# A change to a kernel

A Trainium2 kernel in raw Bass. Each change is traced through the code before it is run; then its result is given, and at the end why.

## The inputs

From the reference program:

~~~python
kernel_name = 'mk_vit_tower_d1_tok_img1024_r4_4554fd'
~~~

The reference program's inputs, by name, type and shape:

~~~text
x: float32 [16, 5, 128, 128]
L0_tok_W: float32 [320, 256]
L0_tok_gamma: float32 [256]
L0_attn_Wq: float32 [256, 1024]
L0_attn_Wk: float32 [256, 1024]
L0_attn_Wv: float32 [256, 1024]
L0_attn_Wg: float32 [256, 1024]
L0_attn_Wa: float32 [256, 16]
L0_attn_ba: float32 [16]
L0_attn_Wo: float32 [1024, 256]
L0_attn_gn_w: float32 [1024]
L0_attn_gn_b: float32 [1024]
L0_ffn_w_router: float32 [256, 8]
L0_ffn_w1: float32 [8, 256, 1024]
L0_ffn_b1: float32 [8, 1024]
L0_ffn_w2: float32 [8, 1024, 256]
L0_ffn_b2: float32 [8, 256]
~~~

## The kernel

This version passes the check below. Parts that the changes do not touch are left out, as marked.

~~~python
from contextlib import ExitStack
import numpy as np
import concourse.bass as bass
from concourse import mybir
F32 = mybir.dt.float32
F32R = mybir.dt.float32r
BF16 = mybir.dt.bfloat16
I32 = mybir.dt.int32
U32 = mybir.dt.uint32
ALU = mybir.AluOpType
ACT = mybir.ActivationFunctionType
AX = mybir.AxisListType
P = 128
B = 16
S = 256
NS = S // P
C, PATCH, SIDE = 5, 8, 128
FEAT = C * PATCH * PATCH
KT = FEAT // P
KREM = FEAT - KT * P
E = 256
EC = E // P
H, D = 16, 64
DI = H * D
NP = DI // P
PQ = NP // 2
X = 8
HID = 1024
HC = HID // P
TOPK = 2
T = B * S
EPS = 1e-5
BLK = 512
BS = BLK // P
CAP = T + BLK
NBLK = T // BLK
HB = 4
NT = (T * TOPK + X * (BLK - 1)) // BLK
LW = S + P
def vit_layer(nc, xT, w_tok, gamma, wq, wk, wv, wg, wa, ba, wo, gn_w, gn_b,
              w_router, w1, b1, w2, b2,
              ident_d, upper_d, ones_d, strict_d, half_d, sel_d, mask_d, iota_d, blk_d, tri8_d, til_d, out):
    with ExitStack() as ctx:
        def sb(name, shape, dt=F32):
            return ctx.enter_context(nc.sbuf_tensor(name, shape, dt))
        def sem(name):
            return ctx.enter_context(nc.semaphore(name))
        h_d = nc.dram_tensor("h_scratch", (B, P, NS * E), F32).ap()
        h2_d = nc.dram_tensor("h2_scratch", (B, P, NS * E), F32).ap()
        lists_d = nc.dram_tensor("expert_rows", (X * CAP, E), F32).ap()
        y_d = nc.dram_tensor("expert_out", (NT * BLK, E), F32).ap()
# ... lines 52 to 76 left out
        xe_sp = [big_r[:, 16384 + j * 1024:16384 + (j + 1) * 1024].rearrange("p (k n) -> p k n", k=EC) for j in range(2)]
        y_sp = [sb(f"y_sp{j}", [P, NP, S], F32R) for j in range(2)]
        xn_sp = [sb(f"xn_sp{j}", [P, EC, S], F32R) for j in range(2)]
        xt_sp = [sb(f"xt_sp{j}", [P, KT + 1, S], F32R) for j in range(2)]
        wt_sp = [sb(f"wt_sp{j}", [P, KT + 1, E], F32R) for j in range(2)]
        xt_f = sb("xt_f", [P, KT + 1, S])
        big_f = sb("big_f", [P, 8192])
        stage_w = [big_f[:, i * 2048:(i + 1) * 2048] for i in range(2)]
        wt_f = big_f[:, 4096:4864].rearrange("p (k n) -> p k n", k=KT + 1)
        sel_f = big_f[0:2 * H, 4864:4864 + H]
        mask_f = big_f[:, 5120:5120 + 2 * P]
        tg = [big_f[:, i * 2048:(i + 1) * 2048].rearrange("p (k n) -> p k n", k=NP) for i in range(2)]
        osb = [big_f[:, 4096 + i * 2048:4096 + (i + 1) * 2048].rearrange("p (k n) -> p k n", k=NP) for i in range(2)]
        w1_f = [big_f[:, i * 2048:(i + 1) * 2048] for i in range(2)]
        w2_f = [big_f[:, 4096 + i * 2048:4096 + (i + 1) * 2048] for i in range(2)]
        mid_f = sb("mid_f", [P, 5120])
        v_sb = mid_f[:, 0:2048].rearrange("p (s n) -> p s n", s=NS)
        yf = mid_f[:, 2048:4096].rearrange("p (k n) -> p k n", k=NP)
        rows_f = [mid_f[:, i * 1024:(i + 1) * 1024].rearrange("p (s n) -> p s n", s=BS) for i in range(2)]
        gel = [mid_f[:, 2048 + i * 512:2048 + (i + 1) * 512] for i in range(2)]
        yo = [mid_f[:, 3072 + i * 1024:3072 + (i + 1) * 1024].rearrange("p (s n) -> p s n", s=BS) for i in range(2)]
        qk_s = [sb(f"qk_s{i}", [P, 2 * S]) for i in range(2)]
        tq = sb("tq", [P, 2 * S])
        dec = [sb(f"dec{i}", [P, LW]) for i in range(2)]
        att = [sb(f"att{i}", [P, LW]) for i in range(2)]
        h1 = sb("h1", [P, NS, E])
        xn1 = sb("xn1", [P, NS, E])
        xs = sb("xs", [P, EC * S])
        hb = sb("hb", [P, NS * E])
        h2 = sb("h2", [P, NS, E])
        xn2 = sb("xn2", [P, NS, E])
        xn2T = sb("xn2T", [P, EC, S])
        cumR = sb("cumR", [2 * H, LW], F32R)
        ccs = sb("ccs", [P, NS, 2 * H])
        ncum = sb("ncum", [P, NS, H])
        zb = sb("zb", [P, NS * H])
        za = sb("za", [P, NS * H])
        ze = sb("ze", [P, NS * H])
        zl = sb("zl", [P, NS * H])
        zm = sb("zm", [P, NS * H])
        la = sb("la", [P, NS, H])
        st = sb("st", [P, NS, 6])
        mv = sb("mv", [P, NS, 2])
        rs = sb("rs", [P, NS, 1])
        mhalf = sb("mhalf", [P, NP])
        st1 = sb("st1", [P, NS, 6])
        mv1 = sb("mv1", [P, NS, 2])
        st1u = sb("st1u", [P, NS, 6])
        mv1u = sb("mv1u", [P, NS, 2])
        rs1 = sb("rs1", [P, 2, NS])
        gst = sb("gst", [P, 6])
        gmv = sb("gmv", [P, NP, 2])
        gm = sb("gm", [P, NP])
        gd = sb("gd", [P, NP])
        gt = sb("gt", [P, NP])
        gr = sb("gr", [P, NP])
        gsc = sb("gsc", [P, NP])
        gbi = sb("gbi", [P, NP])
        lg = sb("lg", [P, NS, X])
        top = sb("top", [P, NS, X])
        topi = sb("topi", [P, NS, X], U32)
        tope = sb("tope", [P, NS, X])
        ntop = sb("ntop", [P, NS, 1])
        tsum = sb("tsum", [P, NS, 1])
        trec = sb("trec", [P, NS, 1])
        idxf = sb("idxf", [P, NS, TOPK])
        pick = sb("pick", [P, NS, TOPK, X])
        both = sb("both", [P, NS, X])
        rank = sb("rank", [P, NS, X])
        rsel = sb("rsel", [P, NS * TOPK])
        junk = sb("junk", [P, X])
        taken = sb("taken", [P, X])
        slot = sb("slot", [P, NS * TOPK], U32)
        slots_all = sb("slots_all", [P, B, NS * TOPK], U32)
        w_all = sb("w_all", [P, B, NS * TOPK])
        iob = sb("iob", [P, X * NBLK])
        tri8 = sb("tri8", [P, X * X])
        til = sb("til", [P, NT * X])
        tmp64 = sb("tmp64", [P, X, X])
        nb = sb("nb", [P, X])
        cb = sb("cb", [P, X])
        cmp = sb("cmp", [P, NT, X])
        cmn = sb("cmn", [P, NT, X])
        te = sb("te", [P, NT])
        tst = sb("tst", [P, NT])
        tva = sb("tva", [P, NT])
        tr0 = sb("tr0", [P, NT])
        dlt = sb("dlt", [P, X])
        idx_all = sb("idx_all", [P, B, NS * TOPK])
        onx = hb[:, :].rearrange("p (n a) -> p n a", a=X)
        dsel = sb("dsel", [P, B * NS * TOPK])
        yrow = sb("yrow", [P, B * NS * TOPK], U32)
        tab = sb("tab", [P, 2 * NT], I32)
        padf = sb("padf", [P, X])
        padi = sb("padi", [P, X], I32)
        zeros = sb("zeros", [P, E])
        b1_sb = [sb(f"b1_{i}", [P, HC]) for i in range(2)]
        b2_sb = [tq[:, i * E:(i + 1) * E] for i in range(2)]
        NG = 3
        ga, gb, hf, f1, f2 = ([mid_f[:, (5 * i + j) * E:(5 * i + j + 1) * E] for i in range(NG)] for j in range(5))
        bank = [ctx.enter_context(nc.psum_tensor(f"bank{i}", [P, 512], F32)) for i in range(8)]
        names = """
        passed mh_done c_in c_sel c_selr c_maskb ws_in0 ws_in1 ws_hi ws_lo wt_in wt_hi wt_lo g_in
        xt_in xt_hi xt_lo tok_ps s1_st s1_mv s1_u s1_v1 s1_st2 s1_mv2 s1_ve s1_rs s1_h s1_xn
        s1_tps s1_xnT s1_aps s1_z b_ve gv_done h_out
        sp_abs sp_e sp_l sp_m sp_la gnh
        xs_in xh_done xl_done cum_ps cc_hi cc_lo ncum_done ct_ps ct_copied v_ps v_act v_dve
        qk_ps g_ps tq_done tg_done silu_done d_ps exp_done s_ps mult_done o_ps o_done gst_done gmv_done
        gn1_ps gn_step gt2_done gn2_ps gr_done yn_done yf_done yh_done yl_done
        wo_ps hb_in h2_done h2_out b_st b_mv b_rs b_xn x2_ps x2_done lg_ps lg_done top_done topi_done ntop_done
        tope_done trec_done wall_done idxf_done pick_done both_done rk_ps rank_done taken_done rsel_done
        slot_done slotc_done scat
        tb zero_done pad_out
        row_in0 row_in1 w1_in0 w1_in1 w2_in0 w2_in1 b_in0 b_in1 xe_ps xe_hi xe_lo w1_hi w1_lo w2_hi w2_lo
        hid_ps gel_done gh_done gl_done y_ps y_done y_out0 y_out1
        ga_in0 ga_in1 ga_in2 hf_in0 hf_in1 hf_in2 f1_done f2_done o_out0 o_out1 o_out2
        """.split()
        M = {n: sem(n) for n in names}
        block = ctx.enter_context(nc.Block())
        def three(part_w, part_x):
            return [(part_w[0], part_x[0]), (part_w[0], part_x[1]), (part_w[1], part_x[0])]
        def f32(ap):
            return ap.bitcast(F32)
        def plain(eng):
            eng.sem_inc(M["passed"])
        W_ATT = [wq, wk, wv, wg]
        w_parts = wsp + [wo_sp]
        @block.sync
        def _(sp):
            for dst, src in ((ident[:, :], ident_d), (gammaB[:, :], gamma.rearrange("(a n) -> a n", a=1).broadcast_to([P, E])),
                             (baB[:, :], ba.rearrange("(a n) -> a n", a=1).broadcast_to([P, H])),
                             (wa_sb[:, :, :], wa.rearrange("(k p) n -> p k n", p=P))):
                sp.dma_start(dst, src).then_inc(M["c_in"], 16)
            sp.dma_start(wt_f[:, 0:KT, :], w_tok[0:KT * P, :].rearrange("(k p) n -> p k n", p=P)).then_inc(M["wt_in"], 16)
            sp.dma_start(wt_f[0:KREM, KT, :], w_tok[KT * P:FEAT, :]).then_inc(M["wt_in"], 16)
            def load_patches(n):
                sp.wait_ge(M["xt_lo"], 2 * n)
                src = xT[:, bass.ds(n * S, S)]
                sp.dma_start(xt_f[:, 0:KT, :], src[0:KT * P, :].rearrange("(k p) n -> p k n", p=P)).then_inc(M["xt_in"], 16)
                sp.dma_start(xt_f[0:KREM, KT, :], src[KT * P:FEAT, :]).then_inc(M["xt_in"], 16)
            def store_h(n):
                sp.wait_ge(M["s1_h"], NS * (n + 1))
                sp.dma_start(h_d[bass.ds(n, 1), :, :].rearrange("a p n -> (a p) n"),
                             h1[:, :, :].rearrange("p s n -> p (s n)")).then_inc(M["h_out"], 16)
            def load_h(b):
                sp.wait_ge(M["h_out"], 16 * (b + 1))
                sp.wait_ge(M["h2_done"], b)
                sp.dma_start(hb[:, :], h_d[bass.ds(b, 1), :, :].rearrange("a p n -> (a p) n")).then_inc(M["hb_in"], 16)
            def store_h2(b):
                sp.wait_ge(M["h2_done"], b + 1)
                sp.dma_start(h2_d[bass.ds(b, 1), :, :].rearrange("a p n -> (a p) n"),
                             h2[:, :, :].rearrange("p s n -> p (s n)")).then_inc(M["h2_out"], 16)
            load_patches(0)
            for i, w in enumerate(W_ATT + [wo]):
                if i >= 2:
                    sp.wait_ge(M["ws_lo"], i - 1)
                sp.dma_start(stage_w[i % 2].rearrange("p (k n) -> p k n", k=EC if i < 4 else NP),
                             w.rearrange("(k p) n -> p k n", p=P)).then_inc(M[f"ws_in{i % 2}"], 16)
            load_patches(1)
            store_h(0)
            load_patches(2)
            store_h(1)
            load_h(0)
            with sp.Fori(1, B - 2) as b:
                load_patches(b + 2)
                store_h(b + 1)
                store_h2(b - 1)
                load_h(b)
            store_h(B - 1)
            for b in range(B - 2, B):
                store_h2(b - 1)
                load_h(b)
            store_h2(B - 1)
            sp.wait_ge(M["tb"], 19)
            sp.wait_ge(M["zero_done"], 1)
            for e in range(X):
                first = sp.value_load(padi[0:1, e:e + 1], min_val=e * CAP, max_val=e * CAP + T)
                sp.dma_start(lists_d[bass.ds(first, BLK), :].rearrange("(s p) n -> p s n", p=P),
                             zeros[:, :].rearrange("p (a n) -> p a n", a=1).broadcast_to([P, BS, E])).then_inc(M["pad_out"], 16)
            sp.wait_ge(M["pad_out"], 16 * X)
            sp.wait_ge(M["scat"], 16 * NS * TOPK * B)
            def load_weights(i, par, n):
                e = sp.value_load(tab[0:1, bass.ds(i, 1)], min_val=0, max_val=X - 1)
                r = sp.value_load(tab[0:1, bass.ds(i + NT, 1)], min_val=0, max_val=X * CAP - BLK)
                sp.wait_ge(M["xe_ps"], EC * 2 * n)
                sp.dma_start(rows_f[par], lists_d[bass.ds(r, BLK), :].rearrange("(s p) n -> p s n", p=P)).then_inc(M[f"row_in{par}"], 16)
                sp.wait_ge(M["w1_lo"], 2 * n)
                sp.dma_start(w1_f[par].rearrange("p (k n) -> p k n", k=EC),
                             w1[bass.ds(e, 1), :, :].rearrange("a (k p) n -> (a p) k n", p=P)).then_inc(M[f"w1_in{par}"], 16)
                sp.wait_ge(M["gh_done"], HC * 2 * n)
                sp.dma_start(b1_sb[par][:, :], b1[bass.ds(e, 1), :, :].rearrange("a p k -> (a p) k")).then_inc(M[f"b_in{par}"], 16)
                sp.wait_ge(M["w2_lo"], 2 * n)
                sp.dma_start(w2_f[par].rearrange("p (k n) -> p k n", k=HC),
                             w2[bass.ds(e, 1), :, :].rearrange("a (k p) n -> (a p) k n", p=P)).then_inc(M[f"w2_in{par}"], 16)
                sp.wait_ge(M["y_done"], 2 * 2 * n)
                sp.dma_start(b2_sb[par][:, :], b2[bass.ds(e, 1), :].broadcast_to([P, E])).then_inc(M[f"b_in{par}"], 16)
            def store_rows(i, par):
                sp.wait_ge(M["y_done"], 2 * (i + 1))
                sp.dma_start(y_d[bass.ds(i * BLK, BLK), :].rearrange("(s p) n -> p s n", p=P), yo[par]).then_inc(M[f"y_out{par}"], 16)
            load_weights(0, 0, 0)
            def two_blocks(q):
                load_weights(2 * q + 1, 1, q)
                store_rows(2 * q, 0)
                load_weights(2 * q + 2, 0, q + 1)
                store_rows(2 * q + 1, 1)
            two_blocks(0)
            with sp.Fori(1, (NT - 1) // 2) as q:
                two_blocks(q)
            store_rows(NT - 1, 0)
            sp.wait_ge(M["h2_out"], 16 * B)
            def load_h2(t, r, n):
                sp.wait_ge(M["f1_done"], t - NG + 1) if t >= NG else None
                sp.dma_start(hf[r], h2_d[t // NS, :, (t % NS) * E:(t % NS + 1) * E]).then_inc(M[f"hf_in{r}"], 16)
            def store_out(t, r):
                sp.wait_ge(M["f2_done"], t + 1)
                sp.dma_start(out[t // NS, (t % NS) * P:(t % NS + 1) * P, :], f2[r]).then_inc(M[f"o_out{r}"], 16)
            sp.wait_ge(M["y_out0"], 16 * ((NT + 1) // 2))
            sp.wait_ge(M["y_out1"], 16 * (NT // 2))
            for t in range(T // P):
                load_h2(t, t % NG, t // NG)
                if t >= 2:
                    store_out(t - 2, (t - 2) % NG)
            store_out(T // P - 2, (T // P - 2) % NG)
            store_out(T // P - 1, (T // P - 1) % NG)
            for r in range(NG):
                sp.wait_ge(M[f"o_out{r}"], 16 * len(range(r, T // P, NG)))
        @block.gpsimd
        def _(pool):
            for n, dst in enumerate((upper, ones, strict, half)):
                pool.dma_start(dst[:, :], (upper_d, ones_d, strict_d, half_d)[n]).then_inc(M["g_in"], 16)
            pool.dma_start(sel_f, sel_d).then_inc(M["c_sel"], 16)
            pool.dma_start(iota8[:, :], iota_d).then_inc(M["g_in"], 16)
            pool.dma_start(wr_sb[:, :, :], w_router.rearrange("(k p) n -> p k n", p=P)).then_inc(M["g_in"], 16)
            pool.dma_start(gnw[:, :], gn_w).then_inc(M["g_in"], 16)
            pool.dma_start(gnb[:, :], gn_b).then_inc(M["g_in"], 16)
            pool.dma_start(iob[:, :], blk_d.broadcast_to(iob.shape)).then_inc(M["g_in"], 16)
            pool.dma_start(tri8[:, :], tri8_d.broadcast_to(tri8.shape)).then_inc(M["g_in"], 16)
            pool.dma_start(til[:, :], til_d.broadcast_to(til.shape)).then_inc(M["g_in"], 16)
            pool.memset(zeros[:, :], 0.0).then_inc(M["zero_done"], 1)
            pool.wait_ge(M["c_sel"], 16)
            pool.tensor_copy(sel_r[:, :], sel_f).then_inc(M["c_selr"], 1)
            pool.dma_start(mask_f, mask_d).then_inc(M["c_maskb"], 16)
            pool.wait_ge(M["c_maskb"], 16)
            pool.tensor_copy(maskb[:, :], mask_f).then_inc(M["c_selr"], 1)
            pool.wait_ge(M["c_in"], 64)
            pool.tensor_copy(identb[:, :], ident[:, :]).then_inc(M["c_selr"], 1)
            pool.memset(mhalf[:, :], -0.5).then_inc(M["mh_done"], 1)
            pool.wait_ge(M["mh_done"], 1)
            def rsqrt(v, given, made, n):
                pool.wait_ge(M[given], n)
                pool.tensor_tensor(v, v, mhalf[:, 0:v.shape[1]], ALU.pow).then_inc(M[made], 1)
            def scatter(b):
                for j in range(NS * TOPK):
                    if j == 0:
                        pool.wait_ge(M["slot_done"], b + 1)
                        plain(pool)
                    pool.indirect_dma_start(out=lists_d[:, :], out_offset=bass.IndirectOffsetOnAxis(ap=slot[:, j:j + 1], axis=0),
                                            in_=xn2[:, j // TOPK, :], in_offset=None).then_inc(M["scat"], 16)
            def image(b, post, post2, nxt):
                if post:
                    rsqrt(gr[:, :], "gv_done", "gr_done", b)
                if nxt:
                    rsqrt(rs1[:, :, :].rearrange("p j s -> p (j s)"), "s1_ve", "s1_rs", b + 2)
                if post2:
                    scatter(b - 2)
                if post:
                    rsqrt(rs[:, :, 0], "b_ve", "b_rs", b)
            rsqrt(rs1[:, :, :].rearrange("p j s -> p (j s)"), "s1_ve", "s1_rs", 1)
            image(0, False, False, True)
            image(1, True, False, True)
            image(2, True, True, True)
            with pool.Fori(3, B - 1) as b:
                image(b, True, True, True)
            image(B - 1, True, True, False)
            rsqrt(gr[:, :], "gv_done", "gr_done", B)
            scatter(B - 2)
            rsqrt(rs[:, :, 0], "b_ve", "b_rs", B)
            scatter(B - 1)
            pool.wait_ge(M["y_out0"], 16 * ((NT + 1) // 2))
            pool.wait_ge(M["y_out1"], 16 * (NT // 2))
            pool.wait_ge(M["tb"], 23)
            for t in range(T // P):
                r = t % NG
                if t >= NG:
                    pool.wait_ge(M["f2_done"], t - NG + 1)
                pool.indirect_dma_start(out=ga[r], out_offset=None, in_=y_d[:, :],
                                        in_offset=bass.IndirectOffsetOnAxis(ap=yrow[:, TOPK * t:TOPK * t + 1], axis=0)).then_inc(M[f"ga_in{r}"], 16)
                pool.indirect_dma_start(out=gb[r], out_offset=None, in_=y_d[:, :],
                                        in_offset=bass.IndirectOffsetOnAxis(ap=yrow[:, TOPK * t + 1:TOPK * t + 2], axis=0)).then_inc(M[f"ga_in{r}"], 16)
        @block.scalar
        def _(act):
            act.wait_ge(M["wt_in"], 32)
            act.activation(wt_sp[0][:, 0:KT, :], wt_f[:, 0:KT, :], ACT.Copy).then_inc(M["wt_hi"], 1)
            act.activation(wt_sp[0][0:KREM, KT, :], wt_f[0:KREM, KT, :], ACT.Copy).then_inc(M["wt_hi"], 1)
            def patches_hi(n):
                act.wait_ge(M["xt_in"], 32 * (n + 1))
                act.wait_ge(M["tok_ps"], n)
                act.activation(xt_sp[0][:, 0:KT, :], xt_f[:, 0:KT, :], ACT.Copy).then_inc(M["xt_hi"], 1)
                act.activation(xt_sp[0][0:KREM, KT, :], xt_f[0:KREM, KT, :], ACT.Copy).then_inc(M["xt_hi"], 1)
            def keep_xnT(n):
                act.wait_ge(M["s1_tps"], n + 1)
                act.wait_ge(M["xl_done"], n)
                act.activation(xs[:, :], bank[7][:, :], ACT.Copy).then_inc(M["s1_xnT"], 1)
            def softplus(n):
                act.wait_ge(M["s1_z"], n + 1)
                act.activation(za[:, :], zb[:, :], ACT.Abs).then_inc(M["sp_abs"], 1)
                act.wait_ge(M["sp_abs"], n + 1)
                act.activation(ze[:, :], za[:, :], ACT.Exp, scale=-1.0).then_inc(M["sp_e"], 1)
                act.wait_ge(M["sp_e"], n + 1)
                act.wait_ge(M["sp_la"], n)
                act.activation(zl[:, :], ze[:, :], ACT.Ln, bias=1.0).then_inc(M["sp_l"], 1)
            def xn_hi(n):
                act.wait_ge(M["s1_xnT"], n + 1)
                act.wait_ge(M["g_ps"], NP * n)
                act.activation(xn_sp[0][:, :, :].rearrange("p k n -> p (k n)"), xs[:, :], ACT.Copy).then_inc(M["xh_done"], 1)
            def scaled_h(n):
                act.wait_ge(M["s1_rs"], n + 1)
                act.wait_ge(M["s1_xn"], NS * (n + 1))
                for s in range(NS):
                    act.activation(h1[:, s, :], h1[:, s, :], ACT.Copy, scale=rs1[:, 0, s:s + 1]).then_inc(M["s1_h"], 1)
            patches_hi(0)
            scaled_h(0)
            for i in range(5):
                act.wait_ge(M[f"ws_in{i % 2}"], 16 * (i // 2 + 1))
                act.activation(w_parts[i][0].rearrange("p k n -> p (k n)"), stage_w[i % 2], ACT.Copy).then_inc(M["ws_hi"], 1)
                if i == 1:
                    keep_xnT(0)
            softplus(0)
            xn_hi(0)
            def tanh_qk(b, c):
                act.wait_ge(M["qk_ps"], NP * b + c + 1)
                act.wait_ge(M["silu_done"], NP * b + c)
                act.activation(tq[:, :], bank[0][:, :], ACT.Tanh, scale=0.5).then_inc(M["tq_done"], 1)
            def tanh_g(b, c, par):
                act.wait_ge(M["g_ps"], NP * b + c + 1)
                act.activation(tg[par][:, c, :], bank[1][:, 0:S], ACT.Tanh, scale=0.5).then_inc(M["tg_done"], 1)
            def decay(b, h):
                act.wait_ge(M["d_ps"], H * b + h + 1)
                act.wait_ge(M["mult_done"], H * b + max(h - 1, 0))
                act.activation(dec[h % 2][:, 0:S], bank[2 + h % 2][:, 0:S], ACT.Exp, bias=ncum[:, 0, h:h + 1])
                act.activation(dec[h % 2][:, S:LW], bank[2 + h % 2][:, S:LW], ACT.Exp, bias=ncum[:, 1, h:h + 1]).then_inc(M["exp_done"], 1)
            def keep_o(b, c, par):
                act.wait_ge(M["o_ps"], NP * b + c + 1)
                act.activation(osb[par][:, c, :], bank[6][:, 0:S], ACT.Copy).then_inc(M["o_done"], 1)
            def affined(pb, par, j):
                act.wait_ge(M["gn_step"], 6 * pb + 6)
                act.wait_ge(M["yl_done"], 2 * pb - 1 + j) if not isinstance(pb, int) or pb > 0 else None
                for c in range(PQ * j, PQ * j + PQ):
                    act.activation(yf[:, c, :], osb[par][:, c, :], ACT.Identity, scale=gsc[:, c:c + 1], bias=gbi[:, c:c + 1]).then_inc(M["yn_done"], 1)
            def y_hi(pb, j):
                act.wait_ge(M["yf_done"], 2 * pb + j + 1)
                act.wait_ge(M["wo_ps"], pb)
                act.activation(y_sp[0][:, PQ * j:PQ * j + PQ, :], yf[:, PQ * j:PQ * j + PQ, :], ACT.Copy).then_inc(M["yh_done"], 1)
            def keep_x2(pb):
                act.wait_ge(M["x2_ps"], pb + 1)
                act.wait_ge(M["lg_ps"], pb)
                act.activation(xn2T[:, :, :].rearrange("p k n -> p (k n)"), bank[7][:, :], ACT.Copy).then_inc(M["x2_done"], 1)
            def top_exp(pb):
                act.wait_ge(M["ntop_done"], pb + 1)
                act.wait_ge(M["wall_done"], pb)
                for s in range(NS):
                    act.activation(tope[:, s, :], top[:, s, :], ACT.Exp, bias=ntop[:, s, :],
                                   accum_out=tsum[:, s, :]).then_inc(M["tope_done"], 1)
            def image(b, par, post, post2, nxt):
                for i in range(2):
                    act.wait_ge(M["v_ps"], 4 * b + i + 1)
                    if i == 0:
                        act.wait_ge(M["o_ps"], NP * b)
                    act.activation(v_sb[:, 0, i * 512:(i + 1) * 512], bank[2 + i][:, :], ACT.Copy).then_inc(M["v_act"], 1)
                tanh_qk(b, 0)
                tanh_g(b, 0, par)
                act.wait_ge(M["ct_ps"], b + 1)
                act.activation(cumR[:, 0:S], bank[7][0:2 * H, 0:S], ACT.Copy)
                act.activation(cumR[:, S:LW], bank[7][0:2 * H, P:S], ACT.Copy).then_inc(M["ct_copied"], 1)
                for c in range(NP):
                    if nxt and c == 6:
                        keep_xnT(b + 1)
                    decay(b, 2 * c)
                    decay(b, 2 * c + 1)
                    if post2 and c == 0:
                        keep_x2(b - 2)
                    if nxt and c == 0:
                        patches_hi(b + 1)
                    if post and c in (2, 3):
                        affined(b - 1, 1 - par, c - 2)
                    if post and c in (4, 6):
                        y_hi(b - 1, c // 2 - 2)
                    if c == 5:
                        if nxt:
                            scaled_h(b + 1)
                        if post2:
                            top_exp(b - 2)
                    if nxt and c == 7:
                        xn_hi(b + 1)
                        softplus(b + 1)
                    if c + 1 < NP:
                        tanh_qk(b, c + 1)
                        tanh_g(b, c + 1, par)
                    keep_o(b, c, par)
            image(0, 0, False, False, True)
            image(1, 1, True, False, True)
            image(2, 0, True, True, True)
            image(3, 1, True, True, True)
            with act.Fori(2, B // 2 - 1) as p:
                image(2 * p, 0, True, True, True)
# ... lines 482 to 492 left out
            def w_hi(name, parts, staged, par, n, i, used, count):
                act.wait_ge(M[f"{name}_in{par}"], 16 * (n + 1))
                act.wait_ge(M[used], count)
                act.activation(parts[0].rearrange("p k n -> p (k n)"), staged[par], ACT.Copy).then_inc(M[f"{name}_hi"], 1)
            def x_hi(i):
                for k in range(EC):
                    act.wait_ge(M["xe_ps"], EC * i + k + 1)
                    act.wait_ge(M["hid_ps"], HC * i)
                    act.activation(xe_sp[0][:, k, :], bank[k][:, :], ACT.Copy).then_inc(M["xe_hi"], 1)
            def hidden(i, par, n, c):
                act.wait_ge(M["hid_ps"], HC * i + c + 1)
                if c == 0:
                    act.wait_ge(M[f"b_in{par}"], 32 * (n + 1))
                act.wait_ge(M["gl_done"], HC * i + max(c - 1, 0))
                act.activation(gel[c % 2], bank[2 + c % HB][:, :], ACT.Gelu_apprx_tanh, bias=b1_sb[par][:, c:c + 1]).then_inc(M["gel_done"], 1)
                act.wait_ge(M["gel_done"], HC * i + c + 1)
                act.wait_ge(M["y_ps"], i)
                act.activation(g_sp[0][:, c, :], gel[c % 2], ACT.Copy).then_inc(M["gh_done"], 1)
            def blockrow(i, par, n, last):
                for c in range(HC):
                    hidden(i, par, n, c)
                    if c == 1:
                        w_hi("w2", w2_sp, w2_f, par, n, i, "y_ps", i)
                if not last:
                    nn = n + (1 if par else 0)
                    x_hi(i + 1)
                    w_hi("w1", w1_sp, w1_f, 1 - par, nn, i + 1, "hid_ps", HC * (i + 1))
            x_hi(0)
            w_hi("w1", w1_sp, w1_f, 0, 0, 0, "wo_ps", B)
            def two_blocks(q):
                blockrow(2 * q, 0, q, False)
                blockrow(2 * q + 1, 1, q, False)
# ... lines 525 to 529 left out
        def _(pe):
# ... lines 531 to 543 left out
            def turn(n, free, count):
                pe.wait_ge(M[free], count)
                pe.wait_ge(M["s1_xn"], NS * (n + 1))
                for k in range(EC):
                    for s in range(NS):
                        mm = pe.transpose(bank[7][:, k * S + s * P:k * S + (s + 1) * P], xn1[:, s, k * P:(k + 1) * P], ident[:, :])
                mm.then_inc(M["s1_tps"], 1)
            def logits(n):
                pe.wait_ge(M["s1_xnT"], n + 1)
                for s in range(NS):
                    for k in range(EC):
                        mm = pe.matmul(bank[7][:, s * H:(s + 1) * H], xs[:, k * S + s * P:k * S + (s + 1) * P], wa_sb[:, k, :],
                                       start=(k == 0), stop=(k == EC - 1))
                mm.then_inc(M["s1_aps"], 1)
            tokens(0, None, 0)
            turn(0, "s1_u", NS)
            logits(0)
            def cum(b):
                if not isinstance(b, int) or b > 1:
                    pe.wait_ge(M["h2_done"], b - 1)
                pe.wait_ge(M["sp_la"], b + 1)
                pe.matmul(bank[7][:, 0:H], upper[:, :], la[:, 0, :], start=True, stop=True)
                pe.matmul(bank[7][:, H:2 * H], ones[:, :], la[:, 0, :], start=True, stop=False)
                pe.matmul(bank[7][:, H:2 * H], upper[:, :], la[:, 1, :], start=False, stop=True).then_inc(M["cum_ps"], 1)
            def cum_rows(b):
                pe.wait_ge(M["ncum_done"], b + 1)
                for s in range(NS):
                    mm = pe.transpose(bank[7][0:2 * H, s * P:(s + 1) * P], ccs[:, s, :], ident[:, :])
                mm.then_inc(M["ct_ps"], 1)
# ... lines 573 to 582 left out
            def project(dst, w, c, m):
                for k in range(EC):
                    for j, (wp, xp) in enumerate(three(wsp[w], xn_sp)):
                        mm = pe.matmul(dst, wp[:, k, c * P:(c + 1) * P], xp[:, k, :],
                                       start=(k == 0 and j == 0), stop=(k == EC - 1 and j == 2))
                if m is not None:
                    mm.then_inc(M[m], 1)
            def qkg(b, c):
                pe.wait_ge(M["silu_done"], NP * b + c)
                project(bank[0][:, 0:S], 0, c, None)
                project(bank[0][:, S:2 * S], 1, c, "qk_ps")
                pe.wait_ge(M["tg_done"], NP * b + c)
                project(bank[1][:, 0:S], 3, c, "g_ps")
# ... lines 596 to 615 left out
            def weighted(b, c):
                pe.wait_ge(M["o_done"], NP * b + c)
                for hh in range(2):
                    h = 2 * c + hh
                    pe.wait_ge(M["mult_done"], H * b + h + 1)
                    dst = bank[6][D * hh:D * hh + D, :]
                    pe.matmul(dst[:, 0:S], v_sb[:, 0, h * D:(h + 1) * D], att[hh][:, 0:S], start=True, stop=False)
                    mm = pe.matmul(dst[:, P:S], v_sb[:, 1, h * D:(h + 1) * D], att[hh][:, S:LW], start=False, stop=True)
                mm.then_inc(M["o_ps"], 1)
            def gn_mean(pb, free, count):
                pe.wait_ge(M[free], count)
                pe.wait_ge(M["gmv_done"], NP * (pb + 1))
                pe.matmul(bank[7][:, 0:NP], half[:, :], gmv[:, :, 0], start=True, stop=True).then_inc(M["gn1_ps"], 1)
            def gn_var(pb):
                pe.wait_ge(M["gt2_done"], pb + 1)
                pe.matmul(bank[7][:, 0:NP], half[:, :], gt[:, :], start=True, stop=True).then_inc(M["gn2_ps"], 1)
# ... lines 632 to 643 left out
            def turn2(pb, free, count):
                pe.wait_ge(M[free], count)
                pe.wait_ge(M["b_xn"], NS * (pb + 1))
                for k in range(EC):
                    for s in range(NS):
                        mm = pe.transpose(bank[7][:, k * S + s * P:k * S + (s + 1) * P], xn2[:, s, k * P:(k + 1) * P], ident[:, :])
                mm.then_inc(M["x2_ps"], 1)
            def route(pb, free, count):
                pe.wait_ge(M[free], count)
                pe.wait_ge(M["x2_done"], pb + 1)
                for s in range(NS):
                    for k in range(EC):
                        mm = pe.matmul(bank[7][:, s * X:(s + 1) * X], xn2T[:, k, s * P:(s + 1) * P], wr_sb[:, k, :],
                                       start=(k == 0), stop=(k == EC - 1))
                mm.then_inc(M["lg_ps"], 1)
            def ranks(pb, free, count):
                pe.wait_ge(M[free], count)
                pe.wait_ge(M["both_done"], pb + 1)
                pe.matmul(bank[7][:, 0:X], strict[:, :], both[:, 0, :], start=True, stop=True)
                pe.matmul(bank[7][:, X:2 * X], ones[:, :], both[:, 0, :], start=True, stop=False)
                pe.matmul(bank[7][:, X:2 * X], strict[:, :], both[:, 1, :], start=False, stop=True)
                pe.matmul(bank[7][:, 2 * X:3 * X], ones[:, :], both[:, 0, :], start=True, stop=False)
                pe.matmul(bank[7][:, 2 * X:3 * X], ones[:, :], both[:, 1, :], start=False, stop=True).then_inc(M["rk_ps"], 1)
# ... lines 667 to 669 left out
            def image(b, post, post2, nxt):
# ... lines 671 to 675 left out
                for c in range(NP):
# ... lines 677 to 698 left out
                    if post and c == 7:
                        out_proj(b - 1, 0, *(("taken_done", b - 1) if post2 else ("s1_z", b + 2)))
                        out_proj(b - 1, 1, None, 0)
                    weighted(b, c)
            image(0, False, False, True)
# ... lines 704 to 716 left out
            out_proj(B - 1, 0, "taken_done", B - 1)
            out_proj(B - 1, 1, None, 0)
            turn2(B - 1, "h2_done", B)
            route(B - 1, "x2_done", B)
            ranks(B - 1, "lg_done", B)
            def turn_rows(i, par, n):
                pe.wait_ge(M[f"row_in{par}"], 16 * (n + 1))
                pe.wait_ge(M["xe_lo"], EC * i)
                for k in range(EC):
                    for s in range(BS):
                        mm = pe.transpose(bank[k][:, s * P:(s + 1) * P], rows_f[par][:, s, k * P:(k + 1) * P], ident[:, :])
                    mm.then_inc(M["xe_ps"], 1)
# ... lines 729 to 750 left out
            def two_blocks(q):
                for par in range(2):
                    layer1(2 * q + par)
                    turn_rows(2 * q + par + 1, 1 - par, q + par)
                    layer2(2 * q + par)
# ... lines 756 to 761 left out
        def _(dve):
# ... lines 763 to 767 left out
            def patches_lo(n):
                dve.wait_ge(M["xt_hi"], 2 * (n + 1))
                dve.wait_ge(M["xt_in"], 32 * (n + 1))
                hi, lo = xt_sp
                dve.tensor_tensor(lo[:, 0:KT, :], xt_f[:, 0:KT, :], f32(hi[:, 0:KT, :]), ALU.subtract).then_inc(M["xt_lo"], 1)
                dve.tensor_tensor(lo[0:KREM, KT, :], xt_f[0:KREM, KT, :], f32(hi[0:KREM, KT, :]), ALU.subtract).then_inc(M["xt_lo"], 1)
            def moments(parts, st_, mv_, sems, n):
                for s in range(NS):
                    dve.bn_stats(st_[:, s, :], parts[s]).then_inc(M[sems[0]], 1)
                dve.wait_ge(M[sems[0]], NS * (n + 1))
                plain(dve)
                for s in range(NS):
                    dve.bn_aggr(mv_[:, s, :], st_[:, s, :]).then_inc(M[sems[1]], 1)
                dve.wait_ge(M[sems[1]], NS * (n + 1))
            def embed(n):
# ... lines 783 to 786 left out
                for s in range(NS):
                    dve.scalar_tensor_tensor(out=h1[:, s, :], in0=tok[s], scalar=mv1[:, s, 0:1], in1=gammaB[:, :],
                                             op0=ALU.subtract, op1=ALU.mult).then_inc(M["s1_u"], 1)
                dve.tensor_scalar(rs1[:, 0, :], mv1[:, :, 1], EPS, None, ALU.add).then_inc(M["s1_v1"], 1)
            def embed_moments(n):
                dve.wait_ge(M["s1_u"], NS * (n + 1))
                moments([h1[:, s, :] for s in range(NS)], st1u, mv1u, ("s1_st2", "s1_mv2"), n)
                dve.wait_ge(M["s1_v1"], n + 1)
                dve.scalar_tensor_tensor(out=rs1[:, 1, :], in0=rs1[:, 0, :], scalar=EPS, in1=mv1u[:, :, 1],
                                         op0=ALU.mult, op1=ALU.add).then_inc(M["s1_ve"], 1)
            def embed_norm(n):
                dve.wait_ge(M["s1_rs"], n + 1)
                dve.wait_ge(M["s1_tps"], n)
                for s in range(NS):
                    dve.tensor_scalar(xn1[:, s, :], h1[:, s, :], mv1u[:, s, 0:1], rs1[:, 1, s:s + 1],
                                      ALU.subtract, ALU.mult).then_inc(M["s1_xn"], 1)
            def decay_logits(n):
                dve.wait_ge(M["s1_aps"], n + 1)
                dve.wait_ge(M["sp_abs"], n)
                dve.tensor_tensor(zb[:, :].rearrange("p (s n) -> p s n", s=NS), bank[7][:, 0:NS * H].rearrange("p (s n) -> p s n", s=NS),
                                  baB[:, :].rearrange("p (a n) -> p a n", a=1).broadcast_to([P, NS, H]), ALU.add).then_inc(M["s1_z"], 1)
                dve.wait_ge(M["s1_z"], n + 1)
                dve.tensor_scalar(zm[:, :], zb[:, :], 0.0, None, ALU.max).then_inc(M["sp_m"], 1)
            def log_decay(n):
                dve.wait_ge(M["sp_l"], n + 1)
                dve.wait_ge(M["sp_m"], n + 1)
                dve.wait_ge(M["cum_ps"], n)
                dve.scalar_tensor_tensor(out=la[:, :, :].rearrange("p t n -> p (t n)"), in0=zm[:, :], scalar=-1.0,
                                         in1=zl[:, :], op0=ALU.mult, op1=ALU.subtract).then_inc(M["sp_la"], 1)
            def xn_lo(n):
                dve.wait_ge(M["xh_done"], n + 1)
                dve.tensor_tensor(xn_sp[1][:, :, :].rearrange("p k n -> p (k n)"), xs[:, :],
                                  f32(xn_sp[0][:, :, :].rearrange("p k n -> p (k n)")), ALU.subtract).then_inc(M["xl_done"], 1)
            def weight_lo(i):
                dve.wait_ge(M["ws_hi"], i + 1)
                dve.tensor_tensor(w_parts[i][1].rearrange("p k n -> p (k n)"), stage_w[i % 2],
                                  f32(w_parts[i][0].rearrange("p k n -> p (k n)")), ALU.subtract).then_inc(M["ws_lo"], 1)
# ... lines 824 to 834 left out
            dve.wait_ge(M["g_in"], 16 * 11)
            dve.tensor_scalar(gnwh[:, :], gnw[:, :], 0.5, None, ALU.mult).then_inc(M["gnh"], 1)
            dve.tensor_scalar(gnbh[:, :], gnb[:, :], 0.5, None, ALU.mult).then_inc(M["gnh"], 1)
            dve.memset(taken[:, :], 0.0).then_inc(M["gnh"], 1)
            dve.wait_ge(M["gnh"], 3)
            def silu(b, c):
                dve.wait_ge(M["tq_done"], NP * b + c + 1)
                dve.wait_ge(M["s_ps"], H * b + max(2 * c - 2, 0))
                dve.scalar_tensor_tensor(out=qk_s[c % 2][:, :], in0=tq[:, :], scalar=1.0, in1=bank[0][:, :],
                                         op0=ALU.add, op1=ALU.mult).then_inc(M["silu_done"], 1)
            def decayed(b, c, h):
                dve.wait_ge(M["s_ps"], H * b + h + 1)
                dve.wait_ge(M["exp_done"], H * b + h + 1)
                dve.wait_ge(M["o_ps"], NP * b + c)
                dve.tensor_tensor(att[h % 2][:, :], bank[4 + h % 2][:, 0:LW], dec[h % 2][:, :], ALU.mult).then_inc(M["mult_done"], 1)
# ... lines 850 to 858 left out
            def spread(pb):
# ... lines 860 to 867 left out
                dve.wait_ge(M["gn_step"], 6 * pb + 3)
                dve.tensor_tensor(gt[:, :], gt[:, :], gmv[:, :, 1], ALU.add).then_inc(M["gt2_done"], 1)
            def affine(pb):
                dve.wait_ge(M["gn2_ps"], pb + 1)
                dve.tensor_scalar(gr[:, :], bank[7][:, 0:NP], 16 * EPS, None, ALU.add).then_inc(M["gv_done"], 1)
            def affine_steps(pb):
                dve.wait_ge(M["gr_done"], pb + 1)
                dve.tensor_tensor(gsc[:, :], gr[:, :], gnwh[:, :], ALU.mult).then_inc(M["gn_step"], 1)
                dve.wait_ge(M["gn_step"], 6 * pb + 4)
                dve.tensor_tensor(gd[:, :], gm[:, :], gsc[:, :], ALU.mult).then_inc(M["gn_step"], 1)
                dve.wait_ge(M["gn_step"], 6 * pb + 5)
                dve.tensor_tensor(gbi[:, :], gnbh[:, :], gd[:, :], ALU.subtract).then_inc(M["gn_step"], 1)
            def gated(pb, par, j):
                dve.wait_ge(M["yn_done"], NP * pb + PQ * (j + 1))
                dve.wait_ge(M["tg_done"], NP * (pb + 1))
                cs = slice(PQ * j, PQ * j + PQ)
                dve.scalar_tensor_tensor(out=yf[:, cs, :], in0=tg[par][:, cs, :], scalar=1.0, in1=yf[:, cs, :],
                                         op0=ALU.add, op1=ALU.mult).then_inc(M["yf_done"], 1)
            def y_lo(pb, j):
                cs = slice(PQ * j, PQ * j + PQ)
                dve.wait_ge(M["yh_done"], 2 * pb + j + 1)
                dve.tensor_tensor(y_sp[1][:, cs, :], yf[:, cs, :], f32(y_sp[0][:, cs, :]), ALU.subtract).then_inc(M["yl_done"], 1)
            def residual(pb):
                dve.wait_ge(M["wo_ps"], pb + 1)
                dve.wait_ge(M["hb_in"], 16 * (pb + 1))
                dve.wait_ge(M["h2_out"], 16 * pb)
                dve.tensor_tensor(h2[:, :, :].rearrange("p s n -> p (s n)"), bank[7][:, :], hb[:, :], ALU.add).then_inc(M["h2_done"], 1)
                dve.wait_ge(M["h2_done"], pb + 1)
                moments([h2[:, s, :] for s in range(NS)], st, mv, ("b_st", "b_mv"), pb)
                dve.tensor_scalar(rs[:, :, 0], mv[:, :, 1], EPS, None, ALU.add).then_inc(M["b_ve"], 1)
            def normed(pb):
                dve.wait_ge(M["b_rs"], pb + 1)
                dve.wait_ge(M["scat"], 16 * NS * TOPK * pb)
                for s in range(NS):
                    dve.tensor_scalar(xn2[:, s, :], h2[:, s, :], mv[:, s, 0:1], rs[:, s, :], ALU.subtract, ALU.mult).then_inc(M["b_xn"], 1)
            def keep_logits(pb):
                dve.wait_ge(M["lg_ps"], pb + 1)
                dve.tensor_copy(lg[:, :, :].rearrange("p s n -> p (s n)"), bank[7][:, 0:NS * X]).then_inc(M["lg_done"], 1)
            def choose(pb):
# ... lines 907 to 910 left out
                dve.wait_ge(M["top_done"], NS * (pb + 1))
                dve.tensor_scalar(ntop[:, :, 0], top[:, :, 0], -1.0, None, ALU.mult).then_inc(M["ntop_done"], 1)
                for s in range(NS):
                    dve.max_index(topi[:, s, :], top[:, s, :], lg[:, s, :]).then_inc(M["topi_done"], 1)
# ... lines 915 to 917 left out
                for s in range(NS):
                    for k in range(TOPK):
                        dve.tensor_scalar(pick[:, s, k, :], iota8[:, :], idxf[:, s, k:k + 1], None, ALU.is_equal).then_inc(M["pick_done"], 1)
                dve.wait_ge(M["pick_done"], NS * TOPK * (pb + 1))
                dve.tensor_tensor(both[:, :, :], pick[:, :, 0, :], pick[:, :, 1, :], ALU.add).then_inc(M["both_done"], 1)
            def weigh(pb):
                dve.wait_ge(M["tope_done"], NS * (pb + 1))
                dve.reciprocal(trec[:, :, 0], tsum[:, :, 0]).then_inc(M["trec_done"], 1)
                dve.wait_ge(M["trec_done"], pb + 1)
                wrow = w_all[:, bass.ds(pb, 1), :].rearrange("p a (s k) -> p (a s) k", s=NS)
                dve.tensor_tensor(wrow, tope[:, :, 0:TOPK], trec[:, :, :].broadcast_to([P, NS, TOPK]), ALU.mult).then_inc(M["wall_done"], 1)
            def keep_ranks(pb):
                dve.wait_ge(M["rk_ps"], pb + 1)
                dve.wait_ge(M["taken_done"], pb)
                dve.tensor_tensor(rank[:, :, :], bank[7][:, 0:NS * X].rearrange("p (s n) -> p s n", s=NS),
                                  taken[:, :].rearrange("p (a n) -> p a n", a=1).broadcast_to([P, NS, X]), ALU.add).then_inc(M["rank_done"], 1)
                dve.wait_ge(M["rank_done"], pb + 1)
                dve.tensor_tensor(taken[:, :], bank[7][:, 2 * X:3 * X], taken[:, :], ALU.add).then_inc(M["taken_done"], 1)
            def place(pb):
                for s in range(NS):
                    for k in range(TOPK):
                        j = TOPK * s + k
                        dve.wait_ge(M["rsel_done"], NS * TOPK * pb + j)
                        dve.tensor_tensor_reduce(junk[:, :], rank[:, s, :], pick[:, s, k, :], 1.0, 0.0, ALU.mult, ALU.add,
                                                 rsel[:, j:j + 1]).then_inc(M["rsel_done"], 1)
                dve.wait_ge(M["rsel_done"], NS * TOPK * (pb + 1))
                dve.wait_ge(M["scat"], 16 * NS * TOPK * pb)
                dve.scalar_tensor_tensor(out=slot[:, :], in0=idxf[:, :, :].rearrange("p s k -> p (s k)"), scalar=float(CAP), in1=rsel[:, :],
                                         op0=ALU.mult, op1=ALU.add).then_inc(M["slot_done"], 1)
                dve.wait_ge(M["slot_done"], pb + 1)
                dve.tensor_copy(slots_all[:, bass.ds(pb, 1), :].rearrange("p a n -> p (a n)"), slot[:, :])
                dve.tensor_copy(idx_all[:, bass.ds(pb, 1), :].rearrange("p a n -> p (a n)"), idxf[:, :, :].rearrange("p s k -> p (s k)")).then_inc(M["slotc_done"], 1)
            def running_sums(b):
                dve.wait_ge(M["cum_ps"], b + 1)
# ... lines 952 to 956 left out
                dve.wait_ge(M["exp_done"], H * b)
                dve.tensor_scalar(ncum[:, :, :], cps, -1.0, None, ALU.mult).then_inc(M["ncum_done"], 1)
            def image(b, par, post, post2, nxt):
                if post:
# ... lines 961 to 1050 left out
            def tb(ins):
                tbc[0] += 1
                ins.then_inc(M["tb"], 1)
                dve.wait_ge(M["tb"], tbc[0])
            cnt = taken[:, :]
            dve.wait_ge(M["taken_done"], B)
            tb(dve.tensor_tensor(tmp64[:, :, :], cnt.rearrange("p (n a) -> p n a", a=1).broadcast_to([P, X, NBLK]),
                                 iob[:, :].rearrange("p (n a) -> p n a", a=NBLK), ALU.is_gt))
            tb(dve.tensor_reduce(nb[:, :], tmp64[:, :, :], AX.X, ALU.add))
            tb(dve.tensor_tensor(tmp64[:, :, :], nb[:, :].rearrange("p (a n) -> p a n", a=1).broadcast_to([P, X, X]),
                                 tri8[:, :].rearrange("p (a n) -> p a n", a=X), ALU.mult))
            tb(dve.tensor_reduce(cb[:, :], tmp64[:, :, :], AX.X, ALU.add))
            tb(dve.tensor_tensor(cmp[:, :, :], cb[:, :].rearrange("p (a n) -> p a n", a=1).broadcast_to([P, NT, X]),
                                 til[:, :].rearrange("p (a n) -> p a n", a=NT), ALU.is_le))
            tb(dve.tensor_tensor(cmn[:, :, :], cmp[:, :, :], nb[:, :].rearrange("p (a n) -> p a n", a=1).broadcast_to([P, NT, X]), ALU.mult))
            tb(dve.tensor_reduce(te[:, :], cmp[:, :, :], AX.X, ALU.add))
            tb(dve.tensor_reduce(tst[:, :], cmn[:, :, :], AX.X, ALU.add))
            tiles = til[:, :].rearrange("p (a n) -> p a n", a=NT)[:, :, 0]
            tb(dve.tensor_scalar(tva[:, :], te[:, :], float(X), None, ALU.is_lt))
            tb(dve.tensor_tensor(te[:, :], te[:, :], tva[:, :], ALU.mult))
            tb(dve.tensor_tensor(tr0[:, :], tiles, tst[:, :], ALU.subtract))
            tb(dve.tensor_tensor(tr0[:, :], tr0[:, :], tva[:, :], ALU.mult))
            tb(dve.tensor_scalar(tr0[:, :], tr0[:, :], float(BLK), None, ALU.mult))
            tb(dve.scalar_tensor_tensor(out=tr0[:, :], in0=te[:, :], scalar=float(CAP), in1=tr0[:, :], op0=ALU.mult, op1=ALU.add))
            tb(dve.tensor_tensor(dlt[:, :], cb[:, :], nb[:, :], ALU.subtract))
            tb(dve.tensor_scalar(dlt[:, :], dlt[:, :], float(BLK), None, ALU.mult))
            tb(dve.scalar_tensor_tensor(out=dlt[:, :], in0=iota8[:, :], scalar=-float(CAP), in1=dlt[:, :], op0=ALU.mult, op1=ALU.add))
            dve.tensor_copy(tab[:, 0:NT], te[:, :])
            dve.tensor_copy(tab[:, NT:2 * NT], tr0[:, :])
            tb(dve.scalar_tensor_tensor(out=padf[:, :], in0=iota8[:, :], scalar=float(CAP), in1=cnt, op0=ALU.mult, op1=ALU.add))
            tb(dve.tensor_copy(padi[:, :], padf[:, :]))
            nch = B * NS * TOPK
# ... lines 1083 to 1085 left out
            tb(dve.tensor_tensor(onx[:, :, :], onx[:, :, :], dlt[:, :].rearrange("p (a n) -> p a n", a=1).broadcast_to([P, nch, X]), ALU.mult))
            tb(dve.tensor_reduce(dsel[:, :], onx[:, :, :], AX.X, ALU.add))
            tb(dve.tensor_tensor(yrow[:, :], slots_all[:, :, :].rearrange("p b j -> p (b j)"), dsel[:, :], ALU.add))
            def w_lo(name, parts, staged, par, i):
                dve.wait_ge(M[f"{name}_hi"], i + 1)
                dve.tensor_tensor(parts[1].rearrange("p k n -> p (k n)"), staged[par], f32(parts[0].rearrange("p k n -> p (k n)")),
                                  ALU.subtract).then_inc(M[f"{name}_lo"], 1)
            def x_lo(i):
                for k in range(EC):
                    dve.wait_ge(M["xe_hi"], EC * i + k + 1)
                    dve.tensor_tensor(xe_sp[1][:, k, :], bank[k][:, :], f32(xe_sp[0][:, k, :]), ALU.subtract).then_inc(M["xe_lo"], 1)
            def hidden_lo(i, c):
                dve.wait_ge(M["gh_done"], HC * i + c + 1)
                dve.tensor_tensor(g_sp[1][:, c, :], gel[c % 2], f32(g_sp[0][:, c, :]), ALU.subtract).then_inc(M["gl_done"], 1)
            def keep_y(i, par, n):
                dve.wait_ge(M["y_ps"], i + 1)
                dve.wait_ge(M[f"y_out{par}"], 16 * n)
                for m in range(2):
                    dve.tensor_tensor(yo[par][:, 2 * m:2 * m + 2, :], bank[6 + m][:, :].rearrange("p (s n) -> p s n", s=2),
                                      b2_sb[par][:, :].rearrange("p (a n) -> p a n", a=1).broadcast_to([P, 2, E]), ALU.add).then_inc(M["y_done"], 1)
            def blockrow(i, par, n, last):
                for c in range(HC):
# ... lines 1108 to 1116 left out
            def two_blocks(q):
                blockrow(2 * q, 0, q, False)
                blockrow(2 * q + 1, 1, q, False)
# ... lines 1120 to 1124 left out
            for t in range(T // P):
# ... lines 1126 to 1128 left out
                dve.wait_ge(M[f"hf_in{r}"], 16 * (t // NG + 1))
                dve.scalar_tensor_tensor(out=f1[r], in0=ga[r], scalar=w[0], in1=hf[r], op0=ALU.mult, op1=ALU.add).then_inc(M["f1_done"], 1)
                dve.wait_ge(M["f1_done"], t + 1)
                if t >= NG:
                    dve.wait_ge(M[f"o_out{r}"], 16 * (t // NG))
                dve.scalar_tensor_tensor(out=f2[r], in0=gb[r], scalar=w[1], in1=f1[r], op0=ALU.mult, op1=ALU.add).then_inc(M["f2_done"], 1)
_INS = ['x', 'L0_tok_W', 'L0_tok_gamma', 'L0_attn_Wq', 'L0_attn_Wk', 'L0_attn_Wv', 'L0_attn_Wg', 'L0_attn_Wa',
        'L0_attn_ba', 'L0_attn_Wo', 'L0_attn_gn_w', 'L0_attn_gn_b', 'L0_ffn_w_router', 'L0_ffn_w1', 'L0_ffn_b1',
        'L0_ffn_w2', 'L0_ffn_b2']
def constants():
    i = np.arange(P)
    before = np.where(i[:, None] <= i[None, :], 0.0, -1e30)
    n = np.arange(X)
    return {
        "c_ident": np.eye(P, dtype=np.float32),
        "c_upper": (i[:, None] <= i[None, :]).astype(np.float32),
        "c_ones": np.ones((P, P), np.float32),
        "c_strict": (i[:, None] < i[None, :]).astype(np.float32),
        "c_half": ((i[:, None] // D == i[None, :] // D) / D).astype(np.float32),
        "c_sel": np.tile(np.eye(H, dtype=np.float32), (2, 1)),
        "c_mask": np.tile(before, (1, 2)).astype(np.float32),
        "c_iota": np.tile(n.astype(np.float32), (P, 1)),
        "c_blk": np.tile(np.arange(NBLK, dtype=np.float32) * BLK, (1, X)).reshape(1, X * NBLK),
        "c_tri8": (n[None, :] <= n[:, None]).astype(np.float32).reshape(1, X * X),
        "c_til": np.repeat(np.arange(NT, dtype=np.float32), X).reshape(1, NT * X),
    }
def laid_out(inputs):
    a = {n: np.asarray(inputs[n]) for n in _INS}
    side = SIDE // PATCH
    a['x'] = a['x'].reshape(B, C, side, PATCH, side, PATCH).transpose(1, 3, 5, 0, 2, 4).reshape(FEAT, T)
    a['L0_attn_gn_w'] = a['L0_attn_gn_w'].reshape(NP, P).T
    a['L0_attn_gn_b'] = a['L0_attn_gn_b'].reshape(NP, P).T
    a['L0_ffn_b1'] = a['L0_ffn_b1'].reshape(X, HC, P).transpose(0, 2, 1)
    return {n: np.ascontiguousarray(v) for n, v in a.items()}
def kernel(**inputs):
# ... lines 1164 to 1167 left out
    for name, a in {**laid_out(inputs), **constants()}.items():
        arrays[f"in_{name}"] = a
        args.append(nc.dram_tensor(f"in_{name}", a.shape, mybir.dt.from_np(a.dtype), kind="ExternalInput").ap())
    out = nc.dram_tensor("out_0", (B, S, E), F32, kind="ExternalOutput").ap()
# ... lines 1172 to 1175 left out
~~~

## The check

Each version is built for the chip and then run in the instruction-level simulator with its race detector on. The run must end, and the outputs must be finite and agree with the reference within bounds. A version can fail by a data race, a semaphore race, a deadlock, NaN or inf, wrong values, a read of memory that it has not written, or a refusal by the build. The simulator fills memory that was never written with NaN and refuses most reads of bytes that still belong to an earlier tile.

## Change 1, to the kernel above

~~~diff
--- before.py
+++ after.py
@@ -189,7 +189,7 @@
         tb zero_done pad_out
         row_in0 row_in1 w1_in0 w1_in1 w2_in0 w2_in1 b_in0 b_in1 xe_ps xe_hi xe_lo w1_hi w1_lo w2_hi w2_lo
         hid_ps gel_done gh_done gl_done y_ps y_done y_out0 y_out1
-        ga_in0 ga_in1 ga_in2 hf_in0 hf_in1 hf_in2 f1_done f2_done o_out0 o_out1 o_out2
+        slc_done ga_in0 ga_in1 ga_in2 hf_in0 hf_in1 hf_in2 f1_done f2_done o_out0 o_out1 o_out2
         """.split()
         M = {n: sem(n) for n in names}
         block = ctx.enter_context(nc.Block())
@@ -352,6 +352,10 @@
             scatter(B - 2)
             rsqrt(rs[:, :, 0], "b_ve", "b_rs", B)
             scatter(B - 1)
+            pool.wait_ge(M["row_in0"], 16 * 3)
+            for j in range(2):
+                pool.indirect_dma_start(out=lists_d[:, :], out_offset=bass.IndirectOffsetOnAxis(ap=slot[:, j:j + 1], axis=0),
+                                            in_=zeros[:, :], in_offset=None, compute_op=ALU.add).then_inc(M["slc_done"], 16)
             pool.wait_ge(M["y_out0"], 16 * ((NT + 1) // 2))
             pool.wait_ge(M["y_out1"], 16 * (NT // 2))
             pool.wait_ge(M["tb"], 23)
~~~

### Trace

1. Hunk 1 adds one semaphore, `slc_done`. Hunk 2, on the gpsimd queue after `scatter(B - 1)`, adds `pool.wait_ge(M["row_in0"], 16 * 3)` and two indirect DMAs. They read `zeros` [128, 256] and the index columns `slot[:, 0:1]` and `slot[:, 1:2]`. With `compute_op=ALU.add` they accumulate into 128 rows each of `lists_d`, adding 16 each to `slc_done`. No other buffer, bank or shape changes.

2. The semaphore: the printed name list plus one more stays below the 256 on the core, of which some are reserved. `slc_done` has increments and no wait, so no wait can be met by the wrong increment.

3. Legality: the accumulate is issued from gpsimd. On its DMA page the Trainium skill ties accumulate during DMA to SWDGE, which is that queue. `zeros`, `lists_d` and the sum are fp32, [128, 256] against rows of E = 256. Nothing is out of shape. The same page requires destination indices to be unique within one DMA. Within column j, each of 128 tokens has its own place in one expert's list, so rows differ; between columns 0 and 1 one token's experts differ, and ranks are counted over `both`, the two choices together, so those rows differ too.

4. Are the operands written first? `zeros` comes from `pool.memset(...)` with `zero_done`. SP waits `zero_done` before the pads and later raises `row_in0`, so the new wait orders the memset transitively. `slot` for image 15 was guarded by `slot_done` >= 16 in `scatter(15)`, and the printed writer `place` has no later image. Both reads are sound.

5. Can the wait block for ever? `row_in0` rises by 16 per `load_weights(i, 0, n)`: blocks 0, 2, 4 give 16, 32, 48. NT = (8192 + 4088) // 512 = 23, so 12 even blocks exist and 48 is reached. SP's printed waits up to block 4 are on `tb`, `scat`, `pad_out`, `xe_ps`, `w1_lo`, `gh_done`, `w2_lo` and `y_done`. Gpsimd has issued all its scatters by then and owes none of the others, so no cycle shows.

6. Earlier accesses to `lists_d`: before any row load SP waits `pad_out` 128 and `scat` 16*4*16 = 1024. So pads and scatters have landed before `row_in0` reaches 48. Block 4's load is complete at 48. It was issued after `xe_ps` >= EC*2*2 = 8, meaning blocks 0 to 3 were already transposed, so their loads had landed too. Everything up to block 4 precedes the accumulates.

7. What about blocks 5 to 22? In `two_blocks(2)`, `load_weights(5, 1, 2)` waits `xe_ps` >= 8, already met, then issues `sp.dma_start(rows_f[par], lists_d[bass.ds(r, BLK), :]...)`. Before that, SP passes `store_rows(3, 1)` with its wait `y_done` >= 8. None of these waits concerns `slc_done`. Block 6 waits `xe_ps` >= 12, again from the PE. The last, block 22, waits `xe_ps` 44. SP never waits for the gpsimd accumulates, and gpsimd waits for no load past block 4.

8. Do the rows meet? Column 0 and 1 of `slot` address the rows `expert * CAP + rank` for image 15's first 128 tokens. The lists hold 8192 rows over 8 experts, about 1024 each, hence roughly two or three blocks per expert; blocks 0 to 4 cover about the first two experts. Rows of image 15 sit near the end of every list, and 256 choices spread across the experts, so later blocks contain many of them. A read by SP's row load and a read-modify-write by gpsimd thus hit the same DRAM bytes.

9. Does adding zero make it harmless? The stored value stays the same, so the outputs probably would too, but the write is still a write unordered with the loads. The DMA page states nothing orders DMAs across engines, and that only the completion semaphore does; no one waits `slc_done`. The later `y_out0`/`y_out1` waits on gpsimd are after issue and do not wait for the accumulates.

10. The two accumulates against each other touch different rows (step 3), so they do not conflict. The middle parts of SP's program used here are all printed.

11. Weighing: operands, indices, counts and progress hold. The one fault is the accumulate into `lists_d` against SP's row loads of blocks 5 to 22, with no ordering in either direction. The forecast is a data race in DRAM, reported regardless of the unchanged values.

Verdict before the run: it fails with a data race (chance of passing: 7 in 100).

### Result

The version failed with a data race.

~~~text
RaceCondition: Single-core race (core 0)
READ(expert_rows) without proper synchronization with prior op WRITE(expert_rows) that updates slc_done to 16, but this READ only waited on slc_done >= 0. Both are SDMA packets (numbered per (queue, engine) ring, over the whole run, in the order their producers registered them): prior is packet #77 on SWDGE queue 0 (qPoolDynamic) engine 0; current is packets on HWDGE queue of SP (qSPDynamicHW) engines 0,1,2,3,4,5,6,7,8,9,10,11,12,13,14,15 (#128 on engine 0): different DMA queues, and nothing but a waited semaphore orders packets across queues. Remedy: wait the earlier DMA's semaphore before is [cut]
Prior Instruction I-819 :  PL DMACopy out=[dt.float32@expert_rows_set:[[256, 36864], [1, 256]]] in=[dt.float32@zeros_set:[[256, 128], [1, 256]], dt.uint32@slot_set:[[4, 128], [1, 1]], R[Pool_last_index_817]] queue=qPoolDynamic mode=Copy oob_is_err=True cce_op=AluOpType.add single_packet=False ant_dge_precooked=False  update:S[slc_done]+=16
Current Instruction I-439 :  SP DMACopy out=[dt.float32@mid_f_set+1024:[[5120, 128], [256, 4], [1, 256]], R64[SP_bcreg0_lo:SP_bcreg0_hi]] in=[dt.float32@expert_rows_set:R[SP_tmp_437][[256, 128], [32768, 4], [1, 256]], R64[SP_bcreg0_lo:SP_bcreg0_hi]] queue=qSPDynamicHW mode=Copy oob_is_err=True cce_op=AluOpType.bypass single_packet=False ant_dge_precooked=True  update:S[row_in1]+=16
~~~

## Trying a fix

Steps 7 to 9 found this. Prior I-819 is the first accumulate, raising `slc_done` to 16; current I-439 is SP's odd-block row load, raising `row_in1`, with `slc_done` waited only to 0. The remedy is cut. Gpsimd must wait for every load; SP's looped load stays simple.

~~~diff
--- before.py
+++ after.py
@@ -353,5 +353,6 @@
             rsqrt(rs[:, :, 0], "b_ve", "b_rs", B)
             scatter(B - 1)
-            pool.wait_ge(M["row_in0"], 16 * 3)
+            pool.wait_ge(M["row_in0"], 16 * ((NT + 1) // 2))
+            pool.wait_ge(M["row_in1"], 16 * (NT // 2))
             for j in range(2):
                 pool.indirect_dma_start(out=lists_d[:, :], out_offset=bass.IndirectOffsetOnAxis(ap=slot[:, j:j + 1], axis=0),
~~~

With NT = 23, the even blocks raise `row_in0` to 192 and the odd ones raise `row_in1` to 176, so both accumulates follow all reads of `lists_d`. SP needs nothing more from gpsimd during those blocks, so no cycle appears, and no buffer is added. The remaining risk is that the two accumulates, unordered with each other, are judged to overlap; their rows differ, as the earlier unordered scatters' rows do. A pass is very likely. Chance of passing: 92 in 100.

The patched version passed the check.

The pass confirms that waiting for all row loads, 12 even and 11 odd, closes the race and builds no cycle; the patched version was not run on a chip. It keeps both accumulates and gives up their overlap with the row loads of blocks 5 to 22. "Gpsimd must wait for every load" is too strong, since the pair may be ordered either way: gpsimd could wait for the full counts of `scat` and `pad_out` in place of `row_in0`, and SP for `slc_done` at 32 before its first row load. That order was not run.

## Why change 1 failed

The deciding rule is in the message and on the Trainium skill's DMA page: nothing in the queues themselves orders DMAs of different queues; a waited completion semaphore does. Before the change, every write of `lists_d` was a pad or a scatter, and SP waited for the full counts of `pad_out` and `scat` ahead of its first row load.

On a chip the pair is equally unordered, but the scatters had landed and the addend is zero, so each row would be rewritten with its own finite value; whether a load overlapping that write returns anything else was not run.

The trace in hindsight. The verdict before the run was right. Steps 7 and 9 decided it, and both hold: SP's later loads wait on nothing that gpsimd's accumulates raise. Recounted: NT = 12280 // 512 = 23, 12 even blocks, `scat` 1024, `xe_ps` 8 before blocks 4 and 5, 12 before block 6, 44 before block 22; all stand. Step 6's "blocks 0 to 3 were already transposed" holds, since `xe_ps` rises EC = 2 per block. Step 8's spread of rows over experts was an estimate from unseen data; the message names the tensor and, by `row_in1`, a load of an odd block, but does not show which rows met. Step 9's "probably" about unchanged outputs stays open: the patched version passed with the accumulates after the loads, which does not test the overlap. Step 10's claim that the two accumulates do not conflict agrees with that pass, where they are still unordered with each other. Step 5's list of SP's waits up to block 4 is incomplete: it omits `zero_done` and the waits of the image stage, such as `xt_lo` and `h2_done`. Gpsimd has done its part for all of these before the new wait, so the step's conclusion stands.

To carry over. When a late DMA writes a DRAM tensor that another queue still reads in a loop, count which trips of that loop the writer's wait covers, and find what makes the remaining trips' reads of the same bytes wait for the writer's completion, directly or through another queue; adding zero does not order anything.
